# A change to a kernel

A Trainium2 kernel in Tile. Each change is traced through the code before it is run; then its result is given, and at the end why.

## The inputs

The reference program's inputs, by name, type and shape:

~~~text
x: float32 [16, 192, 64, 64]
L0_conv_ln1_w: float32 [192]
L0_conv_ln1_b: float32 [192]
L0_conv_in_proj_w: float32 [384, 192]
L0_conv_in_proj_b: float32 [384]
L0_conv_dw_k: float32 [192, 1, 3, 3]
L0_conv_le_k: float32 [192, 1, 3, 3]
L0_conv_decay_logits: float32 [4, 192]
L0_conv_mix_logits: float32 [4, 192]
L0_conv_input_scale: float32 [4, 192]
L0_conv_bn_w: float32 [192]
L0_conv_bn_b: float32 [192]
L0_conv_out_proj_w: float32 [192, 192]
L0_conv_out_proj_b: float32 [192]
L0_conv_ln2_w: float32 [192]
L0_conv_ln2_b: float32 [192]
L0_conv_fc1_w: float32 [768, 192]
L0_conv_fc1_b: float32 [768]
L0_conv_fc2_w: float32 [192, 768]
L0_conv_fc2_b: float32 [192]
L1_conv_w1: float32 [48, 192]
L1_conv_gamma: float32 [48]
L1_conv_beta: float32 [48]
L1_conv_running_mean: float32 [48]
L1_conv_running_var: float32 [48]
L1_conv_w2: float32 [1728, 48]
L1_conv_b2: float32 [1728]
L1_conv_bias: float32 [192]
~~~

## The kernel

This version passes the check below.

~~~python
from contextlib import ExitStack
import concourse.bass as bass
import concourse.tile as tile
from concourse import mybir
from concourse.masks import make_identity
from concourse._compat import with_exitstack
F32 = mybir.dt.float32
AF = mybir.ActivationFunctionType
ALU = mybir.AluOpType
AX = mybir.AxisListType
PSUM = bass.MemoryType.PSUM
C = 192
HW = 64
NPIX = HW * HW
RW = HW + 2
CH = 512
HCH = CH // 2
CR = CH // HW
NCH = NPIX // CH
GR = 2 * CR
NG = HW // GR
NFC = 6
RED = 48
NTAP = 4
GC = 8
NCG = C // GC
BR = 16
NB = HW // BR
AR = CR // 2
PARTS = ((1, 2), (2, 9), (9, 16), (16, 21), (21, NCG))
(LN1W, LN1B, INB, GTB, DW, LE, DEC, MIX, ISC, BNW, BNB, OUTB, LN2W, LN2B, FC2B, BIAS, B2) = (
    0, 1, 2, 3, 4, 13, 22, 26, 30, 34, 35, 36, 37, 38, 39, 40, 41)
NPRM = 50
@with_exitstack
def conv_block_kernel(ctx: ExitStack, tc: tile.TileContext, x, prm, w_in, w_out, w_fc1, b_fc1, w_fc2, w1, bn1, w2, out):
    nc = tc.nc
    n_img_all = x.shape[0]
    n_pairs = n_img_all // 2
    n_half = n_img_all // 2
    xv = x.rearrange("b c h w -> b c (h w)")
    ov = out.rearrange("b c h w -> b c (h w)")
    HALF = (slice(0, 64), slice(64, 128))
    def stt(o, in0, scalar, in1, **kw):
        nc.vector.scalar_tensor_tensor(o, in0, scalar, in1, ALU.mult, ALU.add, **kw)
    def load_cls3(dst, src):
        v = src.rearrange("(t p) n -> p t n", p=64)
        nc.sync.dma_start(dst[0:64], v)
        nc.sync.dma_start(dst[64:128], v)
    cp = ctx.enter_context(tc.tile_pool(name="const", bufs=1))
    dram = ctx.enter_context(tc.tile_pool(name="dram", bufs=1, space=bass.MemoryType.DRAM))
    GE = 2 * GC * BR
    pg_d = [dram.tile([n_half, NB, 2 * HW, (hi - lo) * GE], F32, tag=f"pg_d{i}", name=f"pg_d{i}")
            for i, (lo, hi) in enumerate(PARTS)]
    mixed_d = dram.tile([n_half, NB, 2 * HW, NCG, GC * BR], F32, tag="mixed_d", name="mixed_d")
    dv_d = dram.tile([NCG, 3, 128, GC], F32, tag="dv_d", name="dv_d")
    lv_d = dram.tile([NCG, 2, 5, 128, GC // 2], F32, tag="lv_d", name="lv_d")
    pt3 = cp.tile([128, 3, NPRM], F32, tag="pt3", name="pt3")
    eps5 = cp.tile([128, 1], F32, tag="eps5", name="eps5")
    eps6 = cp.tile([128, 1], F32, tag="eps6", name="eps6")
    ident = cp.tile([128, 128], F32, tag="ident", name="ident")
    k2 = ctx.enter_context(tc.tile_pool(name="k2", bufs=1))
    wo = k2.tile([128, C], F32, tag="wo", name="wo")
    wo2 = k2.tile([128, C], F32, tag="wo2", name="wo2")
    wf1 = k2.tile([128, 3, NFC * 128], F32, tag="wf1", name="wf1")
    place = k2.tile([128, 5 * HW * (GC // 2)], F32, tag="place", name="place")
    wf2 = place[:, 0:NFC * C].rearrange("p (m c) -> p m c", m=NFC)
    bf1 = k2.tile([128, NFC], F32, tag="bf1", name="bf1")
    w1t = k2.tile([128, 3, RED], F32, tag="w1t", name="w1t")
    w2t = k2.tile([RED, NTAP, C], F32, tag="w2t", name="w2t")
    b1 = k2.tile([RED, 4], F32, tag="b1", name="b1")
    s1 = k2.tile([RED, 1], F32, tag="s1", name="s1")
    pv = k2.tile([128, 2, NPRM], F32, tag="pv", name="pv")
    mean64 = k2.tile([128, 64], F32, tag="mean64", name="mean64")
    def load_weights(k):
        if k == 0:
            nc.gpsimd.memset(mean64, 1.0 / C)
            nc.sync.dma_start(wo, w_out[0:128])
            for q in HALF:
                nc.sync.dma_start(wo2[q], w_out[128:C])
        elif k == 1:
            load_cls3(wf1, w_fc1)
        elif k == 2:
            nc.sync.dma_start(wf2, w_fc2.rearrange("(m p) c -> p m c", p=128))
        elif k == 3:
            nc.sync.dma_start(bf1, b_fc1)
            load_cls3(w1t, w1)
            nc.sync.dma_start(w2t, w2[:, 0:NTAP, :])
        else:
            nc.sync.dma_start(b1, bn1)
            nc.sync.dma_start(pv[:, 0], prm[0:128])
            for q in HALF:
                nc.sync.dma_start(pv[q, 1], prm[128:C])
    def finish_weights(k, pb):
        if k == 0:
            nc.scalar.activation(s1, b1[:, 3:4], AF.Sqrt, bias=eps5[0:RED])
            nc.vector.reciprocal(s1, s1)
            nc.vector.tensor_mul(s1, s1, b1[:, 0:1])
            for m in range(NFC):
                for t in range(3):
                    nc.tensor.matmul(pb[:, m:m + 1], wf1[0:64, t, 128 * m:128 * m + 128],
                                     pt3[0:64, t, LN2B:LN2B + 1], start=(t == 0), stop=(t == 2))
            nc.vector.tensor_add(bf1, bf1, pb[:, 0:NFC])
        else:
            nc.vector.tensor_scalar_mul(wf1[:, k - 1], wf1[:, k - 1], pt3[:, k - 1, LN2W:LN2W + 1])
    n_blk = n_half * NB
    NPG = n_blk * GE
    lowp = ctx.enter_context(tc.tile_pool(name="low", bufs=1))
    low = lowp.tile([128, NPG + 5 * HW * (GC // 2)], F32, tag="low", name="low")
    pg_even = low[:, 0:NPG].rearrange("p (n k c j) -> p n k c j", k=2, c=GC, j=BR)
    lm_even = low[:, NPG:].rearrange("p (k m c) -> p k m c", k=5, m=HW)
    tiles3 = lambda a: a.rearrange("p (t n) -> p t n", t=3)
    y_low = low[:, 0:6 * CH].rearrange("p (t w e) -> p t w e", t=3, w=2)
    x2s = [tiles3(low[:, (6 + 3 * i) * CH:(9 + 3 * i) * CH]) for i in range(2)]
    mxs = [tiles3(low[:, (12 + 3 * i) * CH:(15 + 3 * i) * CH]) for i in range(2)]
    early = ExitStack()
    ce = early.enter_context(tc.tile_pool(name="early", bufs=1))
    ones = ce.tile([128, 128], F32, tag="ones", name="ones")
    bias_g = ce.tile([128, C], F32, tag="bias_g", name="bias_g")
    dec_b = ce.tile([128, 2, C // 2], F32, tag="dec_b", name="dec_b")
    bias_q = ce.tile([128, 3, C // 2], F32, tag="bias_q", name="bias_q")
    stats = ce.tile([128, C, 6], F32, tag="stats", name="stats")
    mask = ce.tile([128, 2, 1, HW], F32, tag="mask", name="mask")
    mats = [{"dm": ce.tile([128, 3, HW, GC], F32, tag=f"dm{i}", name=f"dm{i}")} for i in range(2)]
    mats[0]["lm"] = lm_even
    SB_ = 2 * 2 * C * BR
    mid = ce.tile([128, SB_], F32, tag="mid", name="mid")
    mats[1]["lm"] = mid[:, NPG:NPG + 5 * HW * (GC // 2)].rearrange("p (k m c) -> p k m c", k=5, m=HW)
    dev = mid[:, NPG + 5 * HW * (GC // 2):NPG + 5 * HW * (GC // 2) + 2 * C].rearrange("p (e c) -> p e c", e=2)
    lm_first = place.rearrange("p (k m c) -> p k m c", k=5, m=HW)
    lm_of = lambda g: lm_first if g == 1 else mats[g % 2]["lm"]
    bn_sc = cp.tile([128, 2], F32, tag="bn_sc", name="bn_sc")
    bn_bi = cp.tile([128, 2], F32, tag="bn_bi", name="bn_bi")
    mv = cp.tile([128, 2, 2], F32, tag="mv", name="mv")
    def load_dm(g):
        for i, q in enumerate(HALF):
            v = dv_d[g, :, 0:1, :]
            src = bass.AP(v.tensor, v.offset, [[GC, HW], [128 * GC, 3], [1, HW * GC]])
            (nc.sync, nc.gpsimd)[i].dma_start(mats[g % 2]["dm"][q].rearrange("p k m c -> p k (m c)"), src)
    def load_lm(g):
        n = GC // 2
        for i, q in enumerate(HALF):
            v = lv_d[g, i, :, 0:1, :]
            src = bass.AP(v.tensor, v.offset, [[n, HW], [128 * n, 5], [1, HW * n]])
            (nc.sync, nc.gpsimd)[i].dma_start(lm_of(g)[q].rearrange("p k m c -> p k (m c)"), src)
    def load_x2(n):
        p, c = divmod(n, NCH)
        lo, hi = c * CH, (c + 1) * CH
        for i, q in enumerate(HALF):
            nc.sync.dma_start(x2s[n % 2][q], xv[2 * p + i, :, lo:hi].rearrange("(t p) n -> p t n", p=64))
    LASTC = 32 - GC
    def load_y(n, y, queues, ts=(0, 1, 2), last=32):
        p, c = divmod(n, NCH)
        for t, q, i, c0 in ((0, slice(0, 128), 0, 0), (1, slice(0, 128), 1, 0), (2, HALF[0], 0, 128), (2, HALF[1], 1, 128)):
            if t in ts:
                nq = (q.stop - q.start) // 32
                ih, i8 = divmod(2 * p + i, n_half)
                v = mixed_d[i8, c // 2, HALF[ih]].rearrange("w g e -> w (g e)")[:, c0 * BR:(c0 + 32 * nq) * BR]
                for wh in range(2):
                    vw = v[32 * wh:32 * wh + 32].rearrange("w (q e) -> q w e", q=nq)
                    qd, k = (q, wh) if t < 2 else (HALF[wh], i)
                    if last < 32:
                        for b, ncb in ((0, 32), (1, last)):
                            p0 = qd.start + 32 * b
                            queues[0].dma_start(y[p0:p0 + 32, t, k, 0:ncb * BR], vw[b, :, 0:ncb * BR])
                    elif len(queues) == 1:
                        queues[0].dma_start(y[qd, t, k], vw)
                    else:
                        for b in range(nq):
                            p0 = qd.start + 32 * b
                            queues[b % 2].dma_start(y[p0:p0 + 32, t, k], vw[b])
    def turn_back(y, mx, half, t):
        kinds = ("p k (c j) -> p j k c", "p (r k w) -> p r k w") if t < 2 else ("p k (c j) -> p k j c", "p (k r w) -> p k r w")
        blocks = y[:, t].rearrange(kinds[0], j=BR)
        r = slice(half * CR, (half + 1) * CR)
        nc.vector.transpose(mx[:, t].rearrange(kinds[1], k=2, w=32), blocks[:, r] if t < 2 else blocks[:, :, r])
    ctx.enter_context(tc.manual_schedule(engines={
        mybir.EngineType.PE, mybir.EngineType.DVE, mybir.EngineType.Activation, mybir.EngineType.SP, mybir.EngineType.Pool}))
    with ExitStack() as stage:
        ka = stage.enter_context(tc.tile_pool(name="ka", bufs=1))
        wi = ka.tile([128, 3, NCG, 2, GC], F32, tag="wi", name="wi")
        lo = slice(0, 64)
        w0 = place[:, 0:NFC * C].rearrange("p (t n) -> p t n", t=3)
        room = wf1.rearrange("p t m -> p (t m)")
        cut = lambda p, at_, n: room[0:p, at_:at_ + n]
        dg = cut(64, 768, 576).rearrange("p (t k n) -> p t k n", t=3, k=3)
        lnb = cut(64, 1344, 384).rearrange("p (t n) -> p t n", t=3)
        mean_w = cut(64, 0, 128)
        dcol, imp = cut(64, 1728, 64), cut(64, 1792, 64)
        indt, svt = cut(3, 1984, 128), cut(3, 2112, C)
        dec = ka.tile([64, 3, 4], F32, tag="dec", name="dec")
        gain = ka.tile([64, 3, 4], F32, tag="gain", name="gain")
        tmp = ka.tile([64, 3, 4], F32, tag="tmp", name="tmp")
        red = ka.tile([64, 3], F32, tag="red", name="red")
        bp = ka.tile([64, 3], F32, tag="bp", name="bp")
        sv = ka.tile([64, 3, 3, 3], F32, tag="sv", name="sv")
        ind = ka.tile([128, 3], F32, tag="ind", name="ind")
        gts = {}
        def bank():
            return psa.tile([128, CH], F32, tag="pb", name="pb")
        def projection_weights():
            by_group = lambda v: v.rearrange("p (k g c) -> p g k c", k=2, c=GC)
            flat = lambda v: v.rearrange("p g k c -> p (g k c)")
            for t in range(3):
                nc.vector.tensor_scalar_mul(wi[:, t], by_group(w0[:, t]), pt3[:, t, LN1W:LN1W + 1])
            pc = bank()
            for t in range(3):
                nc.tensor.matmul(pc[:, 0:2 * C], mean_w, flat(wi[lo, t]), start=(t == 0), stop=(t == 2))
            return lambda: [nc.vector.tensor_sub(flat(wi[:, t]), flat(wi[:, t]), pc[:, 0:2 * C]) for t in range(3)]
        def decays():
            nc.scalar.activation(dec, pt3[lo, :, DEC:DEC + 4], AF.Sigmoid)
            nc.vector.tensor_scalar(dec, dec, 0.05, 0.995, ALU.max, ALU.min)
            nc.scalar.activation(tmp, pt3[lo, :, ISC:ISC + 4], AF.Tanh)
            nc.vector.tensor_scalar_add(tmp, tmp, 1.0)
            nc.vector.tensor_reduce(red, pt3[lo, :, MIX:MIX + 4], AX.X, ALU.max)
            for t in range(3):
                nc.vector.tensor_scalar(gain[:, t], pt3[lo, t, MIX:MIX + 4], red[:, t:t + 1], None, ALU.subtract)
            nc.scalar.activation(gain, gain, AF.Exp)
        def gains():
            nc.vector.tensor_reduce(red, gain, AX.X, ALU.add)
            nc.vector.reciprocal(red, red)
            nc.vector.tensor_mul(gain, gain, tmp)
            nc.vector.tensor_scalar(tmp, dec, -1.0, 1.0, ALU.mult, ALU.add)
            nc.vector.tensor_mul(gain, gain, tmp)
            for t in range(3):
                nc.vector.tensor_scalar_mul(gain[:, t], gain[:, t], red[:, t:t + 1])
        def diagonals(t):
            for k, v in enumerate((pt3[lo, t, GTB:GTB + 1], dec[:, t, 2:3], dec[:, t, 3:4])):
                nc.vector.tensor_scalar_mul(dg[:, t, k], ident[lo, lo], v)
            nc.vector.tensor_scalar_mul(lnb[:, t], ones[lo], pt3[lo, t, LN1B:LN1B + 1])
        def gate_bias():
            pb = bank()
            for t in range(3):
                nc.tensor.matmul(pb[:, 0:C], lnb[:, t], w0[lo, t, C:2 * C], start=(t == 0), stop=False)
            for t in range(3):
                nc.tensor.matmul(pb[:, 64 * t:64 * t + 64], ones[lo], dg[:, t, 0], start=False, stop=(t == 2))
            nc.vector.tensor_copy(bias_g, pb[:, 0:C])
        def by_half(dst, src):
            for i, q in enumerate(HALF):
                nc.vector.tensor_copy(dst[q].rearrange("p (g c) -> p g c", c=GC // 2),
                                      src[q].rearrange("p (g i c) -> p g i c", i=2, c=GC // 2)[:, :, i])
        def decay_rows():
            pd = bank()[:, 0:2 * C].rearrange("p (k c) -> p k c", k=2)
            for t in range(3):
                for k in range(2):
                    nc.tensor.matmul(pd[:, k, 64 * t:64 * t + 64], ones[lo], dg[:, t, 1 + k],
                                     start=(t == 0 and k == 0), stop=(t == 2 and k == 1))
            for k in range(2):
                by_half(dec_b[:, k], pd[:, k])
        def projection_bias():
            pbp = bank()
            for t in range(3):
                for u in range(3):
                    nc.tensor.matmul(pbp[lo, t:t + 1], w0[lo, u, 64 * t:64 * t + 64], pt3[lo, u, LN1B:LN1B + 1],
                                     start=(u == 0), stop=(u == 2))
            nc.vector.tensor_add(bp, pbp[lo, 0:3], pt3[lo, :, INB])
            nc.vector.memset(ind, 1.0)
            nc.vector.tensor_add(ind[:, 1:2], ident[:, 63:64], ident[:, 127:128])
            nc.vector.tensor_add(ind[:, 2:3], ident[:, 0:1], ident[:, 64:65])
        def tap_sums(t):
            taps9 = pt3[lo, t, DW:DW + 9].rearrange("p (i j) -> p j i", j=3)
            for k, rr in enumerate((slice(0, 3), slice(1, 3), slice(0, 2))):
                nc.vector.tensor_reduce(sv[:, t, k, 1:3], taps9[:, 0::2, rr], AX.X, ALU.add)
                nc.vector.tensor_reduce(sv[:, t, k, 0:1], taps9[:, 1:2, rr], AX.X, ALU.add)
                nc.vector.tensor_add(sv[:, t, k, 0:1], sv[:, t, k, 0:1], sv[:, t, k, 1:2])
                nc.vector.tensor_add(sv[:, t, k, 0:1], sv[:, t, k, 0:1], sv[:, t, k, 2:3])
            nc.vector.tensor_scalar_mul(sv[:, t], sv[:, t], bp[:, t:t + 1])
            nc.vector.tensor_scalar_mul(sv[:, t, :, 1:3], sv[:, t, :, 1:3], -1.0)
        def columns():
            pi = bank()
            nc.tensor.transpose(pi[0:3, 0:128], ind, ident)
            nc.vector.tensor_copy(indt, pi[0:3, 0:128])
        def sums_across(k):
            pr = bank()
            for t in range(3):
                nc.tensor.transpose(pr[0:3, 64 * t:64 * t + 64], sv[:, t, k], ident[lo, lo])
            nc.vector.tensor_copy(svt, pr[0:3, 0:C])
        def conv_bias(k):
            pq = bank()
            nc.tensor.matmul(pq[:, 0:C], indt, svt, start=True, stop=True)
            by_half(bias_q[:, k], pq[:, 0:C])
        slot = lambda k: cut(64, 384 * (k % 2), 384).rearrange("p (t n) -> p t n", t=3)
        def vector(k):
            gv = slot(k)
            nc.vector.memset(gv, 0.0)
            if k < 3:
                nc.vector.tensor_copy(gv[:, :, 62:65], pt3[lo, :, DW + 3 * k:DW + 3 * k + 3])
            elif k < 6:
                le = pt3[lo, :, LE + 3 * (k - 3):LE + 3 * (k - 3) + 3]
                nc.vector.tensor_copy(gv[:, :, 62:65], le[:, :, ::-1])
            else:
                nc.vector.tensor_copy(gv[:, :, 63:64], gain[:, :, k - 4:k - 3])
        def runs(t):
            gv = slot(4)
            if t == 0:
                nc.vector.memset(imp, 0.0)
            for k, vec in ((0, gv[:, t, 63:127]), (1, gv[:, t, 63::-1])):
                run = cut(64, 1856 + 64 * k, 64)
                nc.vector.tensor_scalar_mul(dcol, ones[lo, 0:64], dec[:, t, k:k + 1])
                nc.vector.tensor_copy(imp[:, 0:1], gain[:, t, k:k + 1])
                nc.vector.tensor_tensor_scan(run, dcol, imp, 0.0, ALU.mult, ALU.add)
                nc.vector.tensor_add(vec, vec, run)
        def positions(k):
            pg = bank()
            for t in range(3):
                nc.tensor.transpose(pg[:, 64 * t:64 * t + 64], slot(k)[:, t], ident[lo, lo])
            gts[k] = ka.tile([128, C], F32, tag="gt", name="gt", bufs=4)
            nc.scalar.copy(gts[k], pg[:, 0:C])
        def store_vector(k, part):
            queue = (nc.sync, nc.gpsimd)[part % 2]
            if k < 3:
                n = NCG // 2
                queue.dma_start(dv_d[part * n:part * n + n, k].rearrange("g s c -> s g c"),
                                  gts[k].rearrange("s (g c) -> s g c", c=GC)[:, part * n:part * n + n])
            else:
                n = NCG // 4
                queue.dma_start(lv_d[part * n:part * n + n, :, k - 3].rearrange("g i s c -> s (g i) c"),
                                  gts[k].rearrange("s (g c) -> s g c", c=GC // 2)[:, 2 * part * n:2 * part * n + 2 * n])
        side = {}
        def beside(n, f, *args):
            side.setdefault(n, []).append((f, args))
        beside(0, decays)
        beside(1, gains)
        for t in range(3):
            beside(2 + t, diagonals, t)
        beside(5, gate_bias)
        beside(6, decay_rows)
        beside(7, projection_bias)
        for t in range(3):
            beside(8 + t, tap_sums, t)
        beside(8, columns)
        for k in range(3):
            beside(11 + 2 * k, sums_across, k)
            beside(12 + 2 * k, conv_bias, k)
        for k, n in enumerate((9, 11, 13, 15, 19, 24, 28, 32)):
            beside(n, vector, k)
            if k == 4:
                for t in range(3):
                    beside(n + 1 + t, runs, t)
            end = n + (5 if k == 4 else 2)
            beside(end, positions, k)
            for part in range(2 if k < 3 else 4):
                beside(end + 1 + part, store_vector, k, part)
        for k in (0, 1, 3, 4):
            beside(40 + k, load_weights, k)
        beside(46, load_dm, 0)
        beside(47, load_lm, 0)
        beside(48, load_dm, 1)
        beside(49, load_lm, 1)
        beside(50, lambda: finish_weights(0, bank()))
        for k in range(3):
            beside(51 + k, finish_weights, k + 1, None)
        xp = stage.enter_context(tc.tile_pool(name="xa", bufs=4))
        sp = stage.enter_context(tc.tile_pool(name="sa", bufs=2))
        stg = stage.enter_context(tc.tile_pool(name="stg", bufs=1))
        psa = stage.enter_context(tc.tile_pool(name="psa", bufs=1, space=PSUM))
        n_ac = n_pairs * NCH
        per = BR // AR
        xr = x.rearrange("b (t p) (j u r) w -> b u p t j (r w)", p=64, u=2, r=2)
        ast = [dict() for _ in range(n_ac)]
        stag = {}
        def load_a(n):
            blk, part = divmod(n, per)
            p, u = divmod(blk, 2)
            xa = xp.tile([128, 3, CH], F32, tag="xa", name="xa")
            for i, q in enumerate(HALF):
                for t in range(3):
                    (nc.sync, nc.gpsimd)[i].dma_start(
                        xa[q, t].rearrange("p (g n) -> p g n", n=128), xr[2 * p + i, u, :, t, part * AR:(part + 1) * AR])
            ast[n]["xa"] = xa
        def pixels(n, t, g):
            return ast[n]["xa"][:, t, g * 128:(g + 1) * 128]
        def turn(n):
            xt = psa.tile([128, 3, AR, 128], F32, tag="xt", name="ps_xt")
            for t in range(3):
                for g in range(AR):
                    nc.tensor.transpose(xt[:, t, g], pixels(n, t, g), ident)
            ast[n].update(xt=xt, st6=sp.tile([128, AR, 2, 6], F32, tag="st6", name="st6"),
                          mv=sp.tile([128, AR, 2, 2], F32, tag="mva", name="mva"))
        def variance(n, g):
            s = ast[n]
            for i, q in enumerate(HALF):
                nc.vector.bn_stats(s["st6"][:, g, i], s["xt"][:, :, g, q])
                nc.vector.bn_aggr(s["mv"][:, g, i], s["st6"][:, g, i])
        def deviation(n):
            rs = sp.tile([128, AR, 2], F32, tag="rsa", name="rsa")
            nc.scalar.activation(rs, ast[n]["mv"][:, :, :, 1], AF.Sqrt, bias=eps6)
            nc.vector.reciprocal(rs, rs)
            ast[n]["rs"] = rs
        def project(n):
            blk, part = divmod(n, per)
            if part == 0:
                if blk % 2:
                    both_i = mid.rearrange("p (i o j) -> p i o j", i=2, j=BR)
                else:
                    both_i = stg.tile([128, 2, 2 * C, BR], F32, tag="stg", name="stg")
                stag[blk] = [both_i[:, i] for i in range(2)]
            for g in range(AR):
                ps = [psa.tile([128, 2 * C], F32, tag=f"pj{i}", name=f"ps_pj{i}", bufs=2) for i in range(2)]
                for t in range(3):
                    for i, q in enumerate(HALF):
                        nc.tensor.matmul(ps[i], pixels(n, t, g)[q], wi[q, t].rearrange("p g k c -> p (g k c)"),
                                         start=(t == 0), stop=(t == 2))
                if n + 1 < n_ac:
                    variance(n + 1, g)
                j, rs = part * AR + g, ast[n]["rs"]
                nc.vector.tensor_scalar_mul(stag[blk][0][:, :, j], ps[0], rs[:, g, 0:1])
                nc.scalar.activation(stag[blk][1][:, :, j], ps[1], AF.Copy, scale=rs[:, g, 1:2])
        def each(blk):
            p, u = divmod(blk, 2)
            for i in range(2):
                ih, i8 = divmod(2 * p + i, n_half)
                for par, q in enumerate(HALF):
                    yield i, par, q, i8, 2 * u + par, HALF[ih]
        def store_first(blk):
            for i, par, q, i8, b, qh in each(blk):
                (nc.gpsimd, nc.sync)[par].dma_start(pg_even[qh, i8 * NB + b].rearrange("p k c j -> p (k c j)"),
                                                    stag[blk][i][q, 0:2 * GC].rearrange("p o j -> p (o j)"))
        def store(blk, d, queues):
            lo_, hi_ = PARTS[d]
            for i, par, q, i8, b, qh in each(blk):
                queues[par].dma_start(pg_d[d][i8, b, qh],
                                      stag[blk][i][q, lo_ * 2 * GC:hi_ * 2 * GC].rearrange("p o j -> p (o j)"))
        for dst, src in ((pt3, prm), (w0, w_in)):
            v = src.rearrange("(t p) n -> p t n", p=64)
            nc.sync.dma_start(dst[HALF[0]], v)
            nc.scalar.dma_start(dst[HALF[1]], v)
        make_identity(nc, ident)
        nc.vector.memset(mean_w, 1.0 / C)
        nc.vector.memset(ones, 1.0)
        nc.vector.memset(eps6, 1e-6)
        nc.vector.memset(eps5, 1e-5)
        nc.vector.memset(mask, 1.0)
        for k, r in ((0, 0), (1, HW - 1)):
            nc.vector.memset(mask[:, k, :, r:r + 1], 0.0)
        for c in range(3):
            load_a(c)
        centre = projection_weights()
        turn(0)
        for g in range(AR):
            variance(0, g)
        centre()
        deviation(0)
        for n in range(n_ac):
            if n + 3 < n_ac:
                load_a(n + 3)
            blk, part = divmod(n, per)
            if blk:
                if part == 0:
                    store_first(blk - 1)
                    store(blk - 1, 0, (nc.gpsimd, nc.sync))
                store(blk - 1, part + 1, (nc.gpsimd, nc.sync))
                if part == per - 1:
                    stag.pop(blk - 1)
            if n + 1 < n_ac:
                turn(n + 1)
            project(n)
            if n + 1 < n_ac:
                deviation(n + 1)
            for f, args in side.pop(n, ()):
                f(*args)
        store_first(blk)
        store(blk, 0, (nc.gpsimd, nc.gpsimd))
    with ExitStack() as stage:
        kb = stage.enter_context(tc.tile_pool(name="kb", bufs=1))
        pg_odd = [kb.tile([128, n_blk, 2, GC, BR], F32, tag="pg_o0", name="pg_o0"),
                  mid[:, 0:NPG].rearrange("p (n k c j) -> p n k c j", k=2, c=GC, j=BR)]
        wb = stage.enter_context(tc.tile_pool(name="wb", bufs=2))
        psb = stage.enter_context(tc.tile_pool(name="psb", bufs=2, space=PSUM))
        n_bp = C // 2
        hp_ = GC // 2
        grp = [dict() for _ in range(NCG)]
        bst = [dict() for _ in range(n_bp)]
        def load_pg(g, queue=nc.sync, i0=0, i1=n_half):
            s = grp[g]
            s["pg"] = pg_even if g % 3 == 0 else pg_odd[g % 3 - 1]
            if g:
                d = [lo_ <= g < hi_ for lo_, hi_ in PARTS].index(True)
                lo_ = (g - PARTS[d][0]) * GE
                queue.dma_start(s["pg"].rearrange("p n k c j -> p n (k c j)")[:, i0 * NB:i1 * NB],
                                pg_d[d][i0:i1, :, :, lo_:lo_ + GE].rearrange("i b p e -> p (i b) e"))
        def depthwise(k):
            g, c = divmod(k, hp_)
            s = grp[g]
            ps = psb.tile([128, 2, CH], F32, tag="d", name="ps_d", bufs=2)
            def part(di, src, dst, stop=False):
                for ih, q in enumerate(HALF):
                    for i, o in enumerate(HALF):
                        ch = c + hp_ * i
                        nc.tensor.matmul(dst(ps[o, ih]), mats[g % 2]["dm"][q, di + 1, :, ch], src(s["pg"][q, :, 0, ch]),
                                         start=(di == 0), stop=stop)
            blocks = lambda a: a.rearrange("p (i b) j -> p i b j", b=NB)
            rows4 = lambda a: a.rearrange("p (i j b) -> p i b j", b=NB, j=BR)
            part(0, blocks, rows4)
            part(-1, lambda a: blocks(a)[:, :, 0:NB - 1], lambda a: rows4(a)[:, :, 1:NB])
            part(-1, lambda a: blocks(a)[:, :, NB - 1, 0:BR - 1], lambda a: rows4(a)[:, :, 0, 1:BR])
            part(1, lambda a: blocks(a)[:, :, 1:NB], lambda a: rows4(a)[:, :, 0:NB - 1])
            part(1, lambda a: blocks(a)[:, :, 0, 1:BR], lambda a: rows4(a)[:, :, NB - 1, 0:BR - 1], True)
            q = wb.tile([128, 2, CH], F32, tag="q", name="q", bufs=3)
            edge = lambda a, r: a.rearrange("p k (i h) -> p k i h", h=HW)[:, :, :, r]
            nc.scalar.activation(q, ps, AF.Identity, bias=bias_q[:, 0, k:k + 1])
            for e, r in ((1, 0), (2, HW - 1)):
                nc.scalar.activation(edge(q, r), edge(ps, r), AF.Identity, bias=bias_q[:, e, k:k + 1])
            bst[k]["q"] = q
        def tables(k):
            bst[k]["tab"] = []
            for d in range(2):
                tab = wb.tile([128, 2 * CH], F32, tag=f"tab{d}", name=f"tab{d}")
                nc.scalar.activation(tab.rearrange("p (n h) -> p n h", h=HW), mask[:, d].broadcast_to([128, n_img_all, HW]),
                                     AF.Copy, scale=dec_b[:, d, k:k + 1])
                bst[k]["tab"].append(tab)
        def scans(k):
            q = bst[k]["q"].rearrange("p i n -> p (i n)")
            bst[k]["v"] = []
            for d in range(2):
                tab = bst[k]["tab"][d]
                v = wb.tile([128, 2, CH], F32, tag=f"v{d}", name=f"v{d}")
                vf = v.rearrange("p i n -> p (i n)")
                if d == 0:
                    nc.vector.tensor_tensor_scan(vf, tab, q, 0.0, ALU.mult, ALU.add)
                else:
                    nc.vector.tensor_tensor_scan(vf[:, ::-1], tab[:, ::-1], q[:, ::-1], 0.0, ALU.mult, ALU.add)
                bst[k]["v"].append(v)
        def lmul(k, m, src, dst, start, stop):
            g, c = divmod(k, hp_)
            for i, q in enumerate(HALF):
                for ih, o in enumerate(HALF):
                    nc.tensor.matmul(dst(bst[k]["ps"][i][o]), lm_of(g)[q, m, :, c], src(q, ih), start=start, stop=stop)
        def local(k):
            bst[k]["ps"] = [psb.tile([128, CH], F32, tag="l", name="ps_l", bufs=4) for _ in range(2)]
            img = lambda a: a.rearrange("p (n h) -> p n h", h=HW)
            q = bst[k]["q"]
            lmul(k, 1, lambda h, ih: q[h, ih], lambda a: a, True, False)
            lmul(k, 0, lambda h, ih: img(q[h, ih])[:, :, 0:HW - 1], lambda a: img(a)[:, :, 1:HW], False, False)
            lmul(k, 2, lambda h, ih: img(q[h, ih])[:, :, 1:HW], lambda a: img(a)[:, :, 0:HW - 1], False, False)
        def vertical(k):
            for d in range(2):
                lmul(k, 3 + d, lambda h, ih: bst[k]["v"][d][h, ih], lambda a: a, False, d == 1)
        def sigmoid(k):
            g, c = divmod(k, hp_)
            bst[k]["sg"] = []
            for i in range(2):
                ch = c + hp_ * i
                n = g * GC + ch
                sg = wb.tile([128, CH], F32, tag="sg", name="sg", bufs=2)
                nc.scalar.activation(sg.rearrange("p (i j b) -> p i j b", b=NB, j=BR),
                                     grp[g]["pg"][:, :, 1, ch].rearrange("p (i b) j -> p i j b", b=NB),
                                     AF.Sigmoid, bias=bias_g[:, n:n + 1])
                bst[k]["sg"].append(sg)
        def gate(k):
            g, c = divmod(k, hp_)
            s = grp[g]
            blocks = lambda a: a.rearrange("p (n j) -> p n j", j=BR)
            for i in range(2):
                ch = c + hp_ * i
                o = s["pg"][:, :, 0, ch]
                nc.vector.tensor_mul(o, blocks(bst[k]["ps"][i]), blocks(bst[k]["sg"][i]))
                nc.vector.bn_stats(stats[:, g * GC + ch], o)
            bst[k].clear()
            if c == hp_ - 1:
                if g == NCG - 1:
                    for i in range(2):
                        for wh in range(2):
                            w0_ = 32 * wh
                            (nc.sync, nc.gpsimd)[wh].dma_start(y_low[2 * w0_ + 32:2 * w0_ + 64, 2, i, LASTC * BR:],
                                                              s["pg"][w0_:w0_ + 32, i * NB, 0].rearrange("p c j -> p (c j)"))
                nc.gpsimd.dma_start(mixed_d[:, :, :, g].rearrange("i b p e -> p (i b) e"),
                                    s["pg"][:, :, 0].rearrange("p n c j -> p n (c j)"))
                s.clear()
        def moments(cls):
            chs = (slice(0, 128), slice(128, C))[cls]
            v = stats.rearrange("p c (e k) -> p k e c", k=3)
            return v[:, 1, :, chs], v[:, 2, :, chs], dev[:, :, chs]
        def spread(cls):
            means, sums2, dv = moments(cls)
            n = (128, C - 128)[cls]
            pm = psb.tile([128, CH], F32, tag="l", name="pm", bufs=4)
            for e in range(2):
                nc.tensor.matmul(pm[:, 0:n], ones, means[:, e], start=(e == 0), stop=(e == 1))
            nc.vector.scalar_tensor_tensor(dv, pm[:, 0:n].unsqueeze(1).broadcast_to([128, 2, n]), -1.0 / 256.0, means,
                                           ALU.mult, ALU.add)
            nc.vector.tensor_mul(dv, dv, dv)
            nc.vector.scalar_tensor_tensor(dv, sums2, 2.0 / (n_half * HW), dv, ALU.mult, ALU.add)
        def batch_norm(cls):
            means, _, dv = moments(cls)
            pq = psb.tile([128, CH], F32, tag="l", name="pq", bufs=4)
            for part in (slice(0, 128),) if cls == 0 else HALF:
                for j, src in enumerate((means, dv)):
                    for e in range(2):
                        nc.tensor.matmul(pq[part, j:j + 1], src[:, e], ones[:, 0:1], start=(e == 0), stop=(e == 1))
            nc.vector.tensor_scalar_mul(mv[:, cls], pq[:, 0:2], 1.0 / 256.0)
            sc, bi = bn_sc[:, cls:cls + 1], bn_bi[:, cls:cls + 1]
            nc.scalar.activation(sc, mv[:, cls, 1:2], AF.Sqrt, bias=eps5)
            nc.vector.reciprocal(sc, sc)
            nc.vector.tensor_mul(sc, sc, pv[:, cls, BNW:BNW + 1])
            nc.vector.tensor_mul(bi, sc, mv[:, cls, 0:1])
            nc.vector.tensor_sub(bi, pv[:, cls, BNB:BNB + 1], bi)
        load_pg(0)
        load_pg(1, nc.sync, 0, n_half - 2)
        load_pg(1, nc.gpsimd, n_half - 2, n_half)
        for d in range(1, len(PARTS)):
            store(blk, d, (nc.sync, nc.sync))
        load_pg(2)
        for k in range(-2, n_bp + 1):
            if 0 <= k + 1 < n_bp:
                tables(k + 1)
            if k >= 1:
                vertical(k - 1)
                gate(k - 1)
                g, c = divmod(k, hp_)
                if c == 0 and 0 < g < NCG - 1:
                    load_lm(g + 1)
                if c == 0 and g == 3:
                    load_weights(2)
                if c == 0 and g + 2 < NCG:
                    load_pg(g + 2)
                if c == hp_ - 2 and g + 2 < NCG:
                    load_dm(g + 2)
            if 0 <= k + 1 < n_bp:
                scans(k + 1)
            if k + 2 < n_bp:
                depthwise(k + 2)
            if 0 <= k < n_bp:
                local(k)
                sigmoid(k)
            if k == n_bp - 5 * hp_:
                spread(0)
            if k == n_bp - 5 * hp_ + 1:
                batch_norm(0)
            if k == n_bp - hp_:
                load_y(0, y_low, (nc.sync,), (0, 1))
                load_x2(0)
                load_x2(1)
            if k == n_bp - hp_ // 2:
                load_y(0, y_low, (nc.sync,), (2,), LASTC)
        turn_back(y_low, mxs[0], 0, 0)
        spread(1)
        turn_back(y_low, mxs[0], 0, 1)
        batch_norm(1)
        turn_back(y_low, mxs[0], 0, 2)
    early.close()
    k3 = ctx.enter_context(tc.tile_pool(name="k3", bufs=1))
    n_img = 2
    ximg = [k3.tile([128, 3, HW + 1, RW], F32, tag=f"ximg{i}", name=f"ximg{i}") for i in range(n_img)]
    def border(xi):
        nc.gpsimd.memset(xi[:, :, 0:1], 0.0)
        nc.gpsimd.memset(xi[:, :, :, 0:1], 0.0)
        nc.gpsimd.memset(xi[:, :, :, RW - 1:RW], 0.0)
    spare = ximg[1].rearrange("p t h w -> p (t h w)")
    ys = {n // 2: spare[:, (n - 2) * 3 * CH:n * 3 * CH].rearrange("p (t w e) -> p t w e", t=3, w=2) for n in range(2, NCH, 2)}
    ys[0] = y_low
    pool2 = k3.tile([128, 3, 2], F32, tag="pool2", name="pool2")
    hp2 = ctx.enter_context(tc.tile_pool(name="h2", bufs=2))
    wp = ctx.enter_context(tc.tile_pool(name="w2", bufs=1))
    op = ctx.enter_context(tc.tile_pool(name="o2", bufs=2))
    ps2 = ctx.enter_context(tc.tile_pool(name="ps2", bufs=1, space=PSUM))
    n_ch = n_pairs * NCH
    NPS = NFC // 2
    st = [dict() for _ in range(n_ch)]
    pst = [dict() for _ in range(n_pairs)]
    def both(ps, w, rhs, start, stop):
        for i, q in enumerate(HALF):
            nc.tensor.matmul(ps[q], w(i), rhs(i), start=start, stop=stop)
    def img_of(n):
        r = 1 + (n % NCH) * CR
        return ximg[(n // NCH) % n_img][:, :, r:r + CR, 1:1 + HW]
    def rows(a):
        return a.rearrange("p (h w) -> p h w", w=HW)
    def load(n):
        if n >= 2:
            load_x2(n)
        st[n].update(x2=x2s[n % 2])
    def load_mixed(n):
        if n % 2 == 0 and n >= NCH:
            ys[n // 2] = y_low
            load_y(n, y_low, (nc.sync,))
    def unmix(n):
        for t in range(3 if n else 0):
            turn_back(ys[n // 2], mxs[n % 2], n % 2, t)
        st[n].update(mx=mxs[n % 2])
    def bn_gelu(n):
        mx = st[n]["mx"]
        nc.scalar.activation(mx[:, 0:2], mx[:, 0:2], AF.Gelu, bias=bn_bi[:, 0:1], scale=bn_sc[:, 0:1])
        nc.scalar.activation(mx[:, 2], mx[:, 2], AF.Gelu, bias=bn_bi[:, 1:2], scale=bn_sc[:, 1:2])
    def out_proj(n, t):
        s, img = st[n], img_of(n)
        ps = ps2.tile([128, 2, CH], F32, tag="f1", name="ps_o", bufs=2)[:, :, 0:CH // 2]
        cols = lambda a: a.rearrange("p r (k w) -> p r k w", k=2)
        for wh, qr in enumerate(HALF):
            for i, q in enumerate(HALF):
                nc.tensor.matmul(ps[q, wh], wo2[qr, 64 * t:64 * t + 64], s["mx"][qr, 2, 256 * i:256 * i + 256],
                                 start=True, stop=False)
        for wh in range(2):
            for i, q in enumerate(HALF):
                nc.tensor.matmul(ps[q, wh].rearrange("p (r w) -> p r w", w=32), wo[:, 64 * t:64 * t + 64],
                                 cols(rows(s["mx"][:, i]))[:, :, wh], start=False, stop=True)
        for wh in range(2):
            nc.vector.scalar_tensor_tensor(cols(img[:, t])[:, :, wh], ps[:, wh].rearrange("p (r w) -> p r w", w=32),
                                           pt3[:, t, OUTB:OUTB + 1], cols(rows(s["x2"][:, t]))[:, :, wh], ALU.add, ALU.add)
        if t == 1:
            s["sm"] = hp2.tile([128, 3, HCH], F32, tag="sm", name="sm", bufs=1)
            nc.vector.tensor_add(rows(s["sm"][:, 0:2].rearrange("p k n -> p (k n)")), img[:, 0], img[:, 1])
        if t == 2:
            sm = s["sm"]
            sums(*(rows(a) for a in (sm[:, 0], sm[:, 2], sm[:, 0], sm[:, 1])), img[:, 2, 0:CR // 2], img[:, 2, CR // 2:CR])
    def sums(o0, o1, a0, a1, b0, b1):
        nc.vector.tensor_add(o0, a0, b0)
        for i, q in enumerate(HALF):
            nc.vector.tensor_add(o1[HALF[1 - i]], a1[q], b1[q])
    def mean(name, s0, s1):
        ps = ps2.tile([128, 2, CH], F32, tag="f1", name=name, bufs=2)[:, :, 0:HCH]
        for k, a in enumerate((s0, s1)):
            for i, q in enumerate(HALF):
                nc.tensor.matmul(ps[HALF[i ^ k], k], mean64[q], a[q], start=True, stop=True)
        return ps
    def center(n):
        s, img = st[n], img_of(n)
        pm = mean("ps_m", s["sm"][:, 0], s["sm"][:, 2])
        h = hp2.tile([128, 3, CH], F32, tag="h2", name="h2")
        hr = CR // 2
        for k in range(2):
            nc.vector.tensor_sub(h.rearrange("p t (h w) -> p t h w", w=HW)[:, :, k * hr:(k + 1) * hr], img[:, :, k * hr:(k + 1) * hr],
                                 rows(pm[:, k]).unsqueeze(1).broadcast_to([128, 3, hr, HW]))
        s.update(h=h)
    def squares(n):
        s = st[n]
        sq = wp.tile([128, 3, CH], F32, tag="sq2", name="sq2")
        nc.scalar.activation(sq, s["h"], AF.Square)
        nc.vector.tensor_add(sq[:, 0], sq[:, 0], sq[:, 1])
        v = sq.rearrange("p t (k n) -> p t k n", k=2)
        sums(v[:, 0, 0], v[:, 1, 0], v[:, 0, 0], v[:, 0, 1], v[:, 2, 0], v[:, 2, 1])
        s.update(sq=v)
    def normalize(n):
        s = st[n]
        pw = mean("ps_v", s["sq"][:, 0, 0], s["sq"][:, 1, 0])
        rs = hp2.tile([128, CH], F32, tag="rs2", name="rs2", bufs=1)
        nc.scalar.activation(rs.rearrange("p (k n) -> p k n", k=2), pw, AF.Sqrt, bias=eps6)
        nc.vector.reciprocal(rs, rs)
        nc.vector.tensor_mul(s["h"], s["h"], rs.unsqueeze(1).broadcast_to([128, 3, CH]))
    def first(n, k):
        s = st[n]
        s["gl", k] = []
        for m in (2 * k, 2 * k + 1):
            pf = ps2.tile([128, 2, CH], F32, tag="f1", name="ps_f1", bufs=2)
            for t in range(3):
                for i, q in enumerate(HALF):
                    nc.tensor.matmul(pf[:, i], wf1[q, t, 128 * m:128 * m + 128], s["h"][q, t],
                                     start=(t == 0), stop=(t == 2))
            gl = wp.tile([128, 2, CH], F32, tag="gl", name="gl", bufs=4)
            nc.scalar.activation(gl, pf, AF.Gelu, bias=bf1[:, m:m + 1])
            s["gl", k].append(gl)
    def second(n, k):
        s = st[n]
        if k == 0:
            s["po"] = [ps2.tile([128, CH], F32, tag="f2", name="ps_f2", bufs=3) for _ in range(3)]
        for j, gl in enumerate(s.pop(("gl", k))):
            m = 2 * k + j
            for t in range(3):
                both(s["po"][t], lambda i: wf2[:, m, 64 * t:64 * t + 64], lambda i: gl[:, i], m == 0, m == NFC - 1)
    def final(n):
        p, c = divmod(n, NCH)
        if c == 0:
            pst[p]["sums"] = hp2.tile([128, 3, NCH], F32, tag="sums", name="sums")
        img = img_of(n)
        for t in range(3):
            nc.vector.scalar_tensor_tensor(img[:, t], rows(st[n]["po"][t]), pt3[:, t, FC2B:FC2B + 1], img[:, t],
                                           ALU.add, ALU.add, accum_out=pst[p]["sums"][:, t, c:c + 1])
        st[n].clear()
    def pooled(p):
        s = pst[p]
        pool = hp2.tile([128, 3], F32, tag="pool", name="pool")
        nc.vector.tensor_reduce(pool, s["sums"], AX.X, ALU.add)
        for i, q in enumerate(HALF):
            nc.vector.tensor_scalar_mul(pool2[q, :, i], pool[q], 1.0 / NPIX)
    def squeeze(p):
        s = pst[p]
        pt = ps2.tile([128, CH], F32, tag="a", name="ps_t")
        for t in range(3):
            nc.tensor.matmul(pt[0:RED, 0:2], w1t[:, t], pool2[:, t], start=(t == 0), stop=(t == 2))
        red = hp2.tile([RED, 2], F32, tag="red2", name="red2")
        nc.vector.tensor_scalar(red, pt[0:RED, 0:2], b1[:, 2:3], s1, ALU.subtract, ALU.mult)
        nc.vector.tensor_scalar(red, red, b1[:, 1:2], 0.0, ALU.add, ALU.max)
        s["red"] = red
    def excite(p):
        s = pst[p]
        pk = ps2.tile([128, 3, NTAP, 1], F32, tag="a", name="ps_k")
        for t in range(3):
            for k in range(NTAP):
                both(pk[:, t, k], lambda i: w2t[:, k, 64 * t:64 * t + 64], lambda i: s["red"][:, i:i + 1], True, True)
        taps = hp2.tile([128, 3, NTAP], F32, tag="taps", name="taps")
        nc.vector.tensor_add(taps, pk[:, :, :, 0], pt3[:, :, B2:B2 + NTAP])
        s["taps"] = taps
    def dynamic(p, g, t):
        xi, taps, r = ximg[p % n_img], pst[p]["taps"], g * GR
        o = op.tile([128, GR, HW], F32, tag="o", name="o")
        for k in range(NTAP):
            src = xi[:, t, r + k // 3:r + k // 3 + GR, k % 3:k % 3 + HW]
            w = taps[:, t, k:k + 1]
            if k == 0:
                nc.scalar.activation(o, src, AF.Identity, bias=pt3[:, t, BIAS:BIAS + 1], scale=w)
            else:
                stt(o, src, w, o)
        for i, q in enumerate(HALF):
            nc.gpsimd.dma_start(ov[2 * p + i, 64 * t:64 * t + 64, r * HW:(r + GR) * HW], o[q].rearrange("p h w -> p (h w)"))
    def dynamic_last(p, g, t, dg):
        xi, taps, r = ximg[p % n_img], pst[p]["taps"], g * GR
        o = wp.tile([128, GR, HW], F32, tag="gl", name="ol", bufs=4)
        src = lambda k, r0, nr: xi[:, t, r0 + k // 3:r0 + k // 3 + nr, k % 3:k % 3 + HW]
        if dg is None:
            for k in range(NTAP):
                w = taps[:, t, k:k + 1]
                if k == 0:
                    nc.scalar.activation(o, src(k, r, GR), AF.Identity, bias=pt3[:, t, BIAS:BIAS + 1], scale=w)
                else:
                    stt(o, src(k, r, GR), w, o)
        else:
            ps = ps2.tile([128, 2, CH], F32, tag="f1", name="ps_d", bufs=2)
            for h in range(2):
                for k in range(NTAP):
                    nc.tensor.matmul(rows(ps[:, h]), dg[:, k], src(k, r + h * CR, CR), start=(k == 0), stop=(k == NTAP - 1))
            nc.scalar.activation(o.rearrange("p h w -> p (h w)"), ps.rearrange("p k n -> p (k n)"), AF.Identity,
                                 bias=pt3[:, t, BIAS:BIAS + 1])
        for i, q in enumerate(HALF):
            (nc.sync if dg is None else nc.gpsimd).dma_start(ov[2 * p + i, 64 * t:64 * t + 64, r * HW:(r + GR) * HW],
                                                             o[q].rearrange("p h w -> p (h w)"))
    def at(f, n, *a):
        if n is not None and 0 <= n < n_ch:
            f(n, *a)
    pieces = []
    def piece():
        if pieces:
            dynamic(*pieces.pop(0))
    for n in range(-3, n_ch + 1):
        ended = (n - 1) // NCH if n >= NCH and (n - 1) % NCH == NCH - 1 else None
        if n + 5 < NCH and (n + 5) % 2 == 0:
            load_y(n + 5, ys[(n + 5) // 2], (nc.sync, nc.gpsimd) if n == -3 else (nc.gpsimd,))
        if n == -3:
            border(ximg[0])
        if n == 0:
            nc.vector.memset(pool2, 0.0)
        if n == NCH - 3:
            border(ximg[1])
        early_, late_ = (n + 3, None) if n != -1 else (None, 2)
        at(load, n + 3)
        at(unmix, early_)
        at(load_mixed, n + 4)
        at(first, n, 0)
        at(bn_gelu, early_)
        at(out_proj, n + 2, 0)
        piece()
        at(second, n - 1, NPS - 1)
        at(center, n + 1)
        at(final, n - 1)
        if ended is not None:
            pooled(ended)
        at(first, n, 1)
        if ended is not None:
            squeeze(ended)
        at(out_proj, n + 2, 1)
        at(squares, n + 1)
        at(second, n, 0)
        piece()
        at(normalize, n + 1)
        at(first, n, 2)
        if ended is not None:
            excite(ended)
            if ended < n_pairs - 1:
                pieces += [(ended, g, t) for g in range(NG) for t in range(3)]
        at(out_proj, n + 2, 2)
        at(second, n, 1)
        at(unmix, late_)
        at(bn_gelu, late_)
    dg = mxs[0].rearrange("p t n -> p (t n)")[:, 0:NTAP * 128].rearrange("p (k m) -> p k m", k=NTAP)
    for k in range(NTAP):
        nc.vector.tensor_scalar_mul(dg[:, k], ident, pst[n_pairs - 1]["taps"][:, 2, k:k + 1])
    dynamic_last(n_pairs - 1, 0, 0, None)
    for g in range(NG):
        dynamic_last(n_pairs - 1, g, 1, None)
        if g + 1 < NG:
            dynamic_last(n_pairs - 1, g + 1, 0, None)
        dynamic_last(n_pairs - 1, g, 2, dg)
def _layout(i):
    import numpy as np
    f = {k: np.asarray(v) for k, v in i.items()}
    p0, p1 = "L0_conv_", "L1_conv_"
    col = lambda v: v.reshape(C, -1)
    prm = [f[p0 + "ln1_w"], f[p0 + "ln1_b"], f[p0 + "in_proj_b"][:C], f[p0 + "in_proj_b"][C:], f[p0 + "dw_k"],
           f[p0 + "le_k"], f[p0 + "decay_logits"].T, f[p0 + "mix_logits"].T, f[p0 + "input_scale"].T, f[p0 + "bn_w"],
           f[p0 + "bn_b"], f[p0 + "out_proj_b"], f[p0 + "ln2_w"], f[p0 + "ln2_b"], f[p0 + "fc2_b"], f[p1 + "bias"],
           f[p1 + "b2"]]
    laid = {
        "x": f["x"],
        "prm": np.concatenate([col(v) for v in prm], axis=1),
        "w_in": f[p0 + "in_proj_w"].T,
        "w_out": f[p0 + "out_proj_w"].T,
        "w_fc1": f[p0 + "fc1_w"].T,
        "b_fc1": f[p0 + "fc1_b"].reshape(NFC, 128).T,
        "w_fc2": f[p0 + "fc2_w"].T,
        "w1": f[p1 + "w1"].T,
        "bn1": np.stack([f[p1 + n] for n in ("gamma", "beta", "running_mean", "running_var")], axis=1),
        "w2": f[p1 + "w2"].reshape(C, 9, RED).transpose(2, 1, 0),
    }
    return {k: np.ascontiguousarray(v) for k, v in laid.items()}
def kernel(**inputs):
    import concourse.bacc as _bacc
    from concourse.bass_utils import run_bass_kernel_spmd as _run
    nc = _bacc.Bacc("TRN2", target_bir_lowering=False, num_devices=1)
    arrays, args = {}, []
    for name, a in _layout(inputs).items():
        arrays[f"in_{name}_dram"] = a
        args.append(nc.dram_tensor(f"in_{name}_dram", a.shape, mybir.dt.from_np(a.dtype), kind="ExternalInput").ap())
    args.append(nc.dram_tensor("out_0_dram", inputs["x"].shape, F32, kind="ExternalOutput").ap())
    with tile.TileContext(nc) as tc:
        conv_block_kernel(tc, *args)
    r = _run(nc, [arrays], core_ids=[0])
    return r.results[0]["out_0_dram"]
~~~

## The check

Each version is built for the chip and then run in the instruction-level simulator with its race detector on. The run must end, and the outputs must be finite and agree with the reference within bounds. A version can fail by a data race, a semaphore race, a deadlock, NaN or inf, wrong values, a read of memory that it has not written, or a refusal by the build. The simulator fills memory that was never written with NaN and refuses most reads of bytes that still belong to an earlier tile. Tile gives a tile its slot at its first write; tiles of one tag take their slots in the order in which the code first writes them, while other ready work may be reordered; a deadlock over slots is found when the kernel is built. The race detector takes semaphore waits and drains, with what follows from them, as order. Queue order serves between TensorE's matmuls and transposes, except in the row-tile case below; on another engine it does not order a compute instruction's write after an earlier compute instruction's read, whatever the distance. It also counts as data races, when nothing orders them, two engines on one PSUM bank and 32-partition quadrant, reads included; two matmuls from different row tiles of one tiling mode into one bank and quadrant; and two Pool instructions in which different Q7 cores both read or both write the same 16 partitions, the cores being counted from each operand's start partition. A wait on an engine's compute instruction covers its earlier compute instructions. Most reads of SBUF or PSUM bytes last written under another tensor's name are refused, padding included.

## Change 1, to the kernel above

~~~diff
--- before.py
+++ after.py
@@ -681,9 +681,15 @@
         mx = st[n]["mx"]
         nc.scalar.activation(mx[:, 0:2], mx[:, 0:2], AF.Gelu, bias=bn_bi[:, 0:1], scale=bn_sc[:, 0:1])
         nc.scalar.activation(mx[:, 2], mx[:, 2], AF.Gelu, bias=bn_bi[:, 1:2], scale=bn_sc[:, 1:2])
-    def out_proj(n, t):
+    def products(n, t):
+        ps = ps2.tile([128, 2, CH], F32, tag="f1", name="ps_o", bufs=2)
+        if t == 0:
+            at(center, n + 1, ps[:, :, HCH:CH])
+        if t == 1:
+            at(variance_of, n + 1, ps[:, :, HCH:CH])
+        at(out_proj, n + 2, t, ps[:, :, 0:HCH])
+    def out_proj(n, t, ps):
         s, img = st[n], img_of(n)
-        ps = ps2.tile([128, 2, CH], F32, tag="f1", name="ps_o", bufs=2)[:, :, 0:CH // 2]
         cols = lambda a: a.rearrange("p r (k w) -> p r k w", k=2)
         for wh, qr in enumerate(HALF):
             for i, q in enumerate(HALF):
@@ -706,15 +712,13 @@
         nc.vector.tensor_add(o0, a0, b0)
         for i, q in enumerate(HALF):
             nc.vector.tensor_add(o1[HALF[1 - i]], a1[q], b1[q])
-    def mean(name, s0, s1):
-        ps = ps2.tile([128, 2, CH], F32, tag="f1", name=name, bufs=2)[:, :, 0:HCH]
+    def mean(ps, s0, s1):
         for k, a in enumerate((s0, s1)):
             for i, q in enumerate(HALF):
                 nc.tensor.matmul(ps[HALF[i ^ k], k], mean64[q], a[q], start=True, stop=True)
-        return ps
-    def center(n):
+    def center(n, pm):
         s, img = st[n], img_of(n)
-        pm = mean("ps_m", s["sm"][:, 0], s["sm"][:, 2])
+        mean(pm, s["sm"][:, 0], s["sm"][:, 2])
         h = hp2.tile([128, 3, CH], F32, tag="h2", name="h2")
         hr = CR // 2
         for k in range(2):
@@ -729,11 +733,14 @@
         v = sq.rearrange("p t (k n) -> p t k n", k=2)
         sums(v[:, 0, 0], v[:, 1, 0], v[:, 0, 0], v[:, 0, 1], v[:, 2, 0], v[:, 2, 1])
         s.update(sq=v)
+    def variance_of(n, pw):
+        s = st[n]
+        mean(pw, s["sq"][:, 0, 0], s["sq"][:, 1, 0])
+        s["pw"] = pw
     def normalize(n):
         s = st[n]
-        pw = mean("ps_v", s["sq"][:, 0, 0], s["sq"][:, 1, 0])
         rs = hp2.tile([128, CH], F32, tag="rs2", name="rs2", bufs=1)
-        nc.scalar.activation(rs.rearrange("p (k n) -> p k n", k=2), pw, AF.Sqrt, bias=eps6)
+        nc.scalar.activation(rs.rearrange("p (k n) -> p k n", k=2), s["pw"], AF.Sqrt, bias=eps6)
         nc.vector.reciprocal(rs, rs)
         nc.vector.tensor_mul(s["h"], s["h"], rs.unsqueeze(1).broadcast_to([128, 3, CH]))
     def first(n, k):
@@ -743,8 +750,9 @@
             pf = ps2.tile([128, 2, CH], F32, tag="f1", name="ps_f1", bufs=2)
             for t in range(3):
                 for i, q in enumerate(HALF):
-                    nc.tensor.matmul(pf[:, i], wf1[q, t, 128 * m:128 * m + 128], s["h"][q, t],
-                                     start=(t == 0), stop=(t == 2))
+                    for j, o in enumerate(HALF):
+                        m0 = 128 * m + 64 * j
+                        nc.tensor.matmul(pf[o, i], wf1[q, t, m0:m0 + 64], s["h"][q, t], start=(t == 0), stop=(t == 2))
             gl = wp.tile([128, 2, CH], F32, tag="gl", name="gl", bufs=4)
             nc.scalar.activation(gl, pf, AF.Gelu, bias=bf1[:, m:m + 1])
             s["gl", k].append(gl)
@@ -845,18 +853,17 @@
         at(load_mixed, n + 4)
         at(first, n, 0)
         at(bn_gelu, early_)
-        at(out_proj, n + 2, 0)
+        products(n, 0)
         piece()
+        at(squares, n + 1)
         at(second, n - 1, NPS - 1)
-        at(center, n + 1)
         at(final, n - 1)
         if ended is not None:
             pooled(ended)
         at(first, n, 1)
+        products(n, 1)
         if ended is not None:
             squeeze(ended)
-        at(out_proj, n + 2, 1)
-        at(squares, n + 1)
         at(second, n, 0)
         piece()
         at(normalize, n + 1)
@@ -865,7 +872,7 @@
             excite(ended)
             if ended < n_pairs - 1:
                 pieces += [(ended, g, t) for g in range(NG) for t in range(3)]
-        at(out_proj, n + 2, 2)
+        products(n, 2)
         at(second, n, 1)
         at(unmix, late_)
         at(bn_gelu, late_)
~~~

### Trace

1. The hunks.
- Hunk 1: new `products(n, t)` allocates one `ps_o` tile, tag `f1`, pool `ps2`, `bufs=2`, shape [128, 2, 512] fp32 (two banks). Columns 256:512 go to `center` (t=0) or `variance_of` (t=1). Columns 0:256 go to `out_proj`, which no longer allocates.
- Hunk 2: `mean` takes its PSUM view as an argument; tiles `ps_m` and `ps_v` are gone; `center` takes `pm`.
- Hunk 3: new `variance_of` stores the view in `s["pw"]`; `normalize` reads it later on ScalarE.
- Hunk 4: `first` splits each matmul into two of 64 output partitions, `pf[o, i]`, weights `wf1[q, t, m0:m0 + 64]`.
- Hunk 5: loop order becomes `first 0`, `products 0`, `squares`, `second`, `final`, `first 1`, `products 1`, `second 0`, `normalize`.
- Hunk 6: `products(n, 2)` replaces `out_proj(n + 2, 2)`.

2. Sharing a bank, written-bits. Can `out_proj`'s `start=True` spoil the mean, or the reverse? `mean` writes `ps[HALF[i ^ k], k]` with `start=True, stop=True`, columns 256:512 of bank k. `out_proj` follows in program order with `start=True` on `ps[q, wh]`, columns 0:256, then `start=False`. The Trainium skill, page "PSUM — Partial Sum Buffer", states that a first matmul clears the bits of its bank and quadrants, not the data, and that matmuls complete in program order. The mean is a finished single matmul, so its data survive. No `start=True` of the mean falls between the two halves of an `out_proj` group, so that accumulation is intact.

3. Row tiles in one bank. `mean`, k=0: rows 0:64 write partitions 0:64 of bank 0, rows 64:128 write partitions 64:128. For k=1 they cross: rows 0:64 write partitions 64:128 of bank 1, rows 64:128 write partitions 0:64. `out_proj`, first loop: `wh=0` uses `wo2[0:64]` and writes `ps[q, 0]` for both q. `wh=1` uses `wo2[64:128]` and writes `ps[q, 1]` for both q. All of these have K=64 and M=64, one tiling mode. Two pairs meet:
- Bank 0, partitions 64:128: `mean` from row tile 64:128, `out_proj` from row tile 0:64.
- Bank 1, partitions 64:128: `mean` from row tile 0:64, `out_proj` from row tile 64:128.
The check counts such pairs as races, and queue order does not serve across row tiles. The same skill page says this collision arises at disjoint columns too. Before the change the mean had its own tile, and a slot change put a reader's release between the two writers.

4. Does a semaphore stand between the pair? This needs a wait by the `out_proj` matmul on something that itself waited on the mean.
- t=0: `center` writes the two `tensor_sub` lines, which read `pm[:, k]` on VectorE, before `out_proj` is written. Tile serializes two engines on one bank within a tensor. So `out_proj`'s write into bank `wh` waits on the `tensor_sub` of k=`wh`, which waited on the mean's matmuls into that bank. The chain closes the t=0 pair.
- t=1: `variance_of` holds only `mean(pw, ...)` and `s["pw"] = pw`. The next instruction on TensorE is `out_proj`'s first matmul. The reader, `nc.scalar.activation(rs..., s["pw"], AF.Sqrt, ...)`, comes later in `normalize`. Two TensorE writers in one tile get queue order only. The inputs of `out_proj`'s first-loop matmuls are `wo2` and `s["mx"]`, the latter finished by `bn_gelu(n + 2)` in the previous trip, before this mean exists. No printed line orders the pair.

5. Running the trips, with `NCH` = 8.
- n=-3: all `at` calls in `products` skip (n+1=-2, n+2=-1); three tiles are allocated and never written. The Trainium skill does not say how an unwritten tile is treated. A slot is given only at first write.
- n=-2: only `out_proj(0, t)` runs.
- n=-1: `products(-1, 0)` runs `center(0)` and `out_proj(1, 0)`; then `squares(0)`; then `products(-1, 1)` runs `variance_of(0)` and at once `out_proj(1, 1)`. This is the first trip with the unordered pair. `mx` of chunk 1 came from `bn_gelu(1)` at n=-2.
- A middle trip, n=5: `variance_of(6)` then `out_proj(7, 1)`, the same pair.
- n=n_ch-2: the mean runs alone. From n=n_ch-1 the tiles are unwritten again.

6. Slots of tag `f1`. Order of first writes in a middle trip: pf, pf, P0, pf, pf, P1, pf, pf, P2. P1 is held until the Sqrt in `normalize(n + 1)`. Between P1 and that line stand `squeeze` (tag `a`), `second` (tag `f2`) and `piece` (SBUF). None takes an `f1` slot. `first(n, 2)` is written after `normalize`. P0 is released by VectorE reads inside `products`. No slot waits on a later-written release. The `gl` tiles of `first(n-1, 2)` are still consumed by `second(n - 1, 2)` before `first(n, 1)` needs their slots. Banks remain 4 + 3 + 1 = 8.

7. SBUF slots after the reorder. `sm`, `bufs=1`: the tile of chunk n+1 is read by `center(n + 1)` in `products 0`, and the next is written in `products 1`. `h2`, `bufs=2`: `center(n + 1)` needs the slot of chunk n-1, last read by `first(n - 1, 2)` in the previous trip. `sq2`: written by `squares(n + 1)` before `variance_of` reads it, and free since the previous trip. `st[n].clear()` in `final(n - 1)` touches another chunk than `s["pw"]`. Every read has its writer ahead of it.

8. Split `first`. `pf[o, i]` gets hidden units `128m + 64j` to `128m + 64j + 63` on partitions `64j` onward, matching `bf1[:, m]`. Bank i is written only from row tile `q` = `HALF[i]`. The two groups of a bank lie in different quadrants, so each `start=True` clears only its own bits. The values are unchanged. The matmuls now share the 64×64 mode with the neighbours, but a slot passes to the next tile only after ScalarE's or VectorE's read, which orders the writers.

9. Engine pairs on P1. VectorE's `scalar_tensor_tensor` reads columns 0:256 and ScalarE's Sqrt reads columns 256:512 of the same banks. They lie within one tensor, and Tile serializes that pair.

10. Weighing. Slots, values and written-bits close. One fault remains: in `products(n, 1)` the variance matmul and the `out_proj` matmul come from different row tiles and write partitions 64:128 of the same bank back to back, with no wait between them. It stands on every schedule from n=-1. A build refusal over the unwritten tiles is possible, but no printed line shows it. The forecast is a data race on the PSUM tile `ps_o`.

Verdict before the run: it fails with a data race (chance of passing: 14 in 100).

### Result

The version failed with a data race.

~~~text
PsumBankConflict: PSUM bank conflict (core 0): PE WRITE(ps_o_12420) and the earlier PE WRITE(ps_o_12420) both use PSUM bank 0, partitions 64-95, and nothing orders them: the earlier instruction is PE instruction #6277 and engine PE is only synchronized with PE instructions through #6275. PSUM collision: two Tensor Engine matmuls from different row tiles (stationary operands at SBUF partitions 64 and 0, tiling mode 64x64) write the same PSUM bank quadrant (partitions 64-127 and 64-127) without ordering. The PE array runs different row tiles of one tiling mode concurrently; on trn2 this is NRT error 1004 (PSUM_COLLISION) at 4 or more fp32 columns per matmul and silently wrong sums at 1-2 columns.
Prior Instruction I-12422 :  PE Matmult out=[dt.float32@ps_o_12420_set+65792:[[1024, 64], [1, 256]]] in=[dt.float32@sq2_12414_set+98304:[[1536, 64], [1, 256]], dt.float32@mean64_85_set+4096:[[64, 64], [1, 64]]] start_tensor_calc=True stop_tensor_calc=True tile_size=(64, 64) tile_position=(64, 64) 
Current Instruction I-12426 :  PE Matmult out=[dt.float32@ps_o_12420_set+65536:[[1024, 64], [1, 256]]] in=[dt.float32@low_89_set+8960:[[9472, 64], [1, 256]], dt.float32@wo2_76_set+64:[[192, 64], [1, 64]]] start_tensor_calc=True stop_tensor_calc=False tile_size=(64, 64) tile_position=(0, 64) 
~~~

## Trying a fix

Steps 3, 4 and 10 found this fault: I-12422 is the variance mean from row tile 64, with `sq2_12414` moving; I-12426 is `out_proj` with `wo2` from row tile 0. Both write bank 0, partitions 64-127, of `ps_o_12420`. A reader must stand between them.

~~~diff
--- before.py
+++ after.py
@@ -737,9 +737,10 @@
         s = st[n]
         mean(pw, s["sq"][:, 0, 0], s["sq"][:, 1, 0])
-        s["pw"] = pw
+        rs = hp2.tile([128, CH], F32, tag="rs2", name="rs2", bufs=1)
+        nc.scalar.activation(rs.rearrange("p (k n) -> p k n", k=2), pw, AF.Sqrt, bias=eps6)
+        s["rs"] = rs
     def normalize(n):
         s = st[n]
-        rs = hp2.tile([128, CH], F32, tag="rs2", name="rs2", bufs=1)
-        nc.scalar.activation(rs.rearrange("p (k n) -> p k n", k=2), s["pw"], AF.Sqrt, bias=eps6)
+        rs = s["rs"]
         nc.vector.reciprocal(rs, rs)
         nc.vector.tensor_mul(s["h"], s["h"], rs.unsqueeze(1).broadcast_to([128, 3, CH]))
~~~

The Sqrt now reads columns 256:512 of both banks before `out_proj(n + 2, 1)` is written. It waits for the mean's four matmuls, and Tile makes the `out_proj` writes wait for it, as the `tensor_sub` lines do at t=0. The one `rs2` slot is free: its last reader is the previous trip's `tensor_mul`. No tile or byte is added. A second race later in the run, hidden so far, is the main risk. Chance of passing: 87 in 100.

The patched version passed the check.

The pass confirms that the moved Sqrt orders the writers at t=1, in both banks; hunks were not tested singly, and the patched version was not run on a chip. It cures the fault and gives up the freedom of `out_proj(n + 2, 1)`, and of the matmuls queued behind it, to run before that Sqrt. "A reader must stand between them" is too strong: matching row tiles or separate tiles would serve. Writing `out_proj` before `variance_of` is another place, untried.

## Why change 1 failed

Rule, from the message and the Trainium skill, page "PSUM — Partial Sum Buffer", which agree: matmuls from different row tiles of one tiling mode may not write one bank and quadrant unordered. Before the change `mean` had its own `f1` tile: tiles in the two different slots share no bank, and where a slot is used again its release orders the writers. Step 3 named only the release.

By the skill page such writes raise error 1004 from 4 fp32 columns per matmul upward; these have 256, so a run on a chip would report it if the two overlapped in time (not run).

The trace in hindsight. Steps 3 and 4 decided it and hold on the deciding pair. Step 3's "at disjoint columns too" stretched the page, whose disjoint-column measurements concern two engines; the message confirms it for row tiles. Step 4's closing of t=0 rested on Tile's serializing of two engines in one tensor; the patched version uses the same order at t=1, and its pass bears both out. `low` offset 8960 = 7680 + 1024 + 256 is `mxs[1]`, an odd chunk, likely chunk 1 at n=-1 as step 5 said. The doubt over unwritten tiles is settled: the build accepted them.

To carry over. When a change packs two matmul results into one PSUM tile, list for each bank and quadrant the start partition of every writer's stationary operand. Where two differ within one tiling mode, find the wait between them, since disjoint columns and queue order do not protect the pair.
